# A change to a kernel

A Trainium2 kernel in raw Bass. Each change is traced through the code before it is run; then its result is given, and at the end why.

## The inputs

The reference program's inputs, by name, type and shape:

~~~text
x: float32 [8, 256, 128]
itok_B_0_7: int32 [8]
itok_B_0_3: int32 [8]
L0_cond_wi: float32 [512, 128]
L0_cond_wo: float32 [128, 512]
L0_cond_common_wi_a: float32 [16, 128]
L0_cond_common_wi_b: float32 [512, 16]
L0_cond_common_wo_a: float32 [16, 512]
L0_cond_common_wo_b: float32 [128, 16]
L0_cond_experts_wi_a: float32 [8, 16, 128]
L0_cond_experts_wi_b: float32 [8, 512, 16]
L0_cond_experts_wo_a: float32 [8, 16, 512]
L0_cond_experts_wo_b: float32 [8, 128, 16]
L0_ffn_Wg: float32 [4, 128, 4]
L0_ffn_bg: float32 [4, 4]
L0_ffn_W1: float32 [4, 128, 512]
L0_ffn_b1: float32 [4, 512]
L0_ffn_W2: float32 [4, 512, 128]
L0_ffn_b2: float32 [4, 128]
L1_cond_lora_A: float32 [4, 16, 128]
L1_cond_lora_B: float32 [4, 128, 16]
L1_cond_lang_embed: float32 [4, 128]
L1_ffn_w1_w: float32 [512, 128]
L1_ffn_w1_s: float32 [512]
L1_ffn_w2_w: float32 [512, 128]
L1_ffn_w2_s: float32 [512]
L1_ffn_h1_w: float32 [512, 512]
L1_ffn_h1_s: float32 [512]
L1_ffn_h2_w: float32 [512, 512]
L1_ffn_h2_s: float32 [512]
L1_ffn_w3_w: float32 [128, 512]
L1_ffn_w3_s: float32 [128]
~~~

## The kernel

This version passes the check below. Parts that the changes do not touch are left out, as marked.

~~~python
from contextlib import ExitStack
import concourse.bass as bass
from concourse import mybir
ACT = mybir.ActivationFunctionType
ALU = mybir.AluOpType
AX_X = mybir.AxisListType.X
F32 = mybir.dt.float32
F32R = mybir.dt.float32r
I32 = mybir.dt.int32
P = 128
BATCHES, SEQ, D = 8, 256, 128
TOKENS = BATCHES * SEQ
CHUNK = 512
CHUNKS = TOKENS // CHUNK
PER_CHUNK = CHUNK // SEQ
F = 512
FC = F // P
RANK = 16
LORA_EXPERTS, LANGS = 8, 4
COND_ALPHA = 2.0
EXPERTS, ROUNDS = 4, 4
STEPS = CHUNKS * EXPERTS
BLOCKS = CHUNK // P
EARLY = 6
AHEAD = 4
LORA_W = D + F + F + D
MOE_AT = {0: [0], 1: [1], 2: [2], 3: [3], 4: [4], 5: [5], 6: [6, 7]}
FFN_PIECES = 3 + 2 * FC
WARM = 11
RING = 6
MOE_PIECES = 2 * EXPERTS * F // F
V_B1, V_B2, V_S1, V_S2, V_H1, V_H2, V_S3, V_WG = 0, 16, 20, 24, 28, 32, 36, 37
V_N = V_WG + ROUNDS * EXPERTS
MERGES = 2 * BATCHES + 2
Y_COND = BATCHES
Y_MOE = Y_COND + ROUNDS * STEPS
ADD0 = 2
ADD_MOE = ADD0 + ROUNDS * STEPS
LO_MOE = 2 * ROUNDS * STEPS
Z_ALL = 2 * CHUNKS
GATE_OPS = 11
GATED, H1, H2, W3, PROJECT, MIXTURE = range(6)
FFN_UNITS = ([(GATED, 0, 0), (GATED, 0, 1), (MIXTURE, CHUNKS - 1, 0), (GATED, 0, 2), (GATED, 0, 3)]
             + [(GATED, c, f) for c in range(1, CHUNKS - 1) for f in range(FC)]
             + [(PROJECT, CHUNKS - 1, 0), (H1, 0, 0), (H1, 0, 1), (GATED, CHUNKS - 1, 0), (GATED, CHUNKS - 1, 1),
                (H1, 0, 2), (GATED, CHUNKS - 1, 2), (GATED, CHUNKS - 1, 3), (H1, 0, 3)]
             + [(H1, c, o) for c in range(1, CHUNKS) for o in range(FC)]
             + [(H2, 0, o) for o in range(FC)]
             + [u for c in range(1, CHUNKS) for u in [(H2, c, o) for o in range(FC)] + [(W3, c - 1, 0)]]
             + [(W3, CHUNKS - 1, 0)])
FFN_STAGES = ([(GATED, c) for c in range(CHUNKS - 1)] + [(PROJECT, CHUNKS - 1), (GATED, CHUNKS - 1)]
              + [(H1, c) for c in range(CHUNKS)] + [(H2, 0)]
              + [u for c in range(1, CHUNKS) for u in [(H2, c), (W3, c - 1)]] + [(W3, CHUNKS - 1)])
SLOTS = 5
def hidden_at(kind, c):
    return CHUNKS * kind + c
def wide_at(kind, c):
    return CHUNKS * (kind - H1) + c
def adaln_ffn(nc, x_t, batch_ids, cond_base, lora_all, lang_lora, lang_embed,
              moe_w, vecs, gate_bias, ffn_w, out_t):
    ctx = ExitStack()
    with ctx:
        def sb(name, shape, dt):
            return ctx.enter_context(nc.sbuf_tensor(name, shape, dt))
        def sem(name):
            return ctx.enter_context(nc.semaphore(name))
# ... lines 67 to 69 left out
        xlo = sb("xlo", [P, CHUNKS, CHUNK], F32R)
        moe_hi = sb("moe_hi", [P, 2, EXPERTS * F], F32R)
        moe_lo = sb("moe_lo", [P, 2, EXPERTS * F], F32R)
        ffn_hi = sb("ffn_hi", [P, FFN_PIECES, F], F32R)
        ffn_lo = sb("ffn_lo", [P, FFN_PIECES, F], F32R)
        lang_hi = sb("lang_hi", [P, BATCHES, D], F32R)
        lang_lo = sb("lang_lo", [P, BATCHES, D], F32R)
        hid_hi = sb("hid_hi", [P, 3, FC, CHUNK], F32R)
        hid_lo = sb("hid_lo", [P, 3, FC, CHUNK], F32R)
        act_out = sb("act_out", [P, 2, 2, CHUNK], F32)
        cw_all = sb("cw_all", [P, 2, EXPERTS, CHUNK], F32)
        prod = sb("prod", [P, 2, CHUNK], F32)
        stage = sb("stage", [P, RING * F], F32)
# ... lines 83 to 86 left out
        emb = sb("emb", [P, BATCHES], F32)
        gbias = sb("gbias", [P, ROUNDS * EXPERTS], F32)
        ids = sb("ids", [1, 2 * BATCHES], I32)
        ident = sb("ident", [P, P], F32)
# ... lines 91 to 96 left out
        wins = sb("wins", [P, BLOCKS, EXPERTS], F32)
        chosen = sb("chosen", [P, BLOCKS, EXPERTS], F32)
        top = sb("top", [P, BLOCKS], F32)
        below = sb("below", [P, BLOCKS, EXPERTS], F32)
        below_ch = sb("below_ch", [P, BLOCKS, EXPERTS], F32)
        second = sb("second", [P, BLOCKS], F32)
        half_gap = sb("half_gap", [P, BLOCKS, EXPERTS], F32)
        tanh_gap = sb("tanh_gap", [P, BLOCKS, EXPERTS], F32)
        cw_tok = sb("cw_tok", [P, EXPERTS, BLOCKS], F32)
        cw_row = sb("cw_row", [EXPERTS * BLOCKS, P], F32)
        cw_dram = nc.dram_tensor("cw_dram", [2, EXPERTS * CHUNK], F32).ap()
        base = cur[:, CHUNKS - 2:CHUNKS, :]
        lora = stage[:, 0:2 * LORA_W].rearrange("p (h n) -> p h n", h=2)
        lang_f = [at.rearrange("p h (b n) -> p (h b) n", n=2 * D) for at in (act_out[:, 0, :, :], prod[:])]
        merged = act_out[:, 1, :, :]
        mer_hi = ffn_hi[:, 0:2 * AHEAD, :].rearrange("p (b m) f -> p b m f", m=2)
        mer_lo = ffn_lo[:, 0:2 * AHEAD, :].rearrange("p (b m) f -> p b m f", m=2)
        moe_raw = cw_all[:].rearrange("p s e t -> p s (e t)")
        silu = stage[:, 0:FC * CHUNK].rearrange("p (f t) -> p f t", t=CHUNK)
        ffn_raw = stage[:].rearrange("p (i f) -> p i f", f=F)
        bank = ctx.enter_context(nc.psum_tensor("bank", [P, 8, CHUNK], F32))
        MERGE, GATE, LAST = 6, 7, 1
        x_in = [sem(f"x_in{c}") for c in range(CHUNKS)]
        ids_in, base_in, lang_in, small_in = (sem(n) for n in ("ids_in", "base_in", "lang_in", "small_in"))
        lora_in = [sem(f"lora_in{b}") for b in range(BATCHES)]
        moe_in = [sem(f"moe_in{i}") for i in range(4)]
        ffn_in = [sem(f"ffn_in{i}") for i in range(2)]
        const_done = sem("const_done")
        x0_hi, x0_split = sem("x0_hi"), sem("x0_split")
        merge_done = sem("merge_done")
        merge_free = sem("merge_free")
        mer_hi_done, mer_lo_done = sem("mer_hi_done"), sem("mer_lo_done")
        moe_hi_done, moe_lo_done = sem("moe_hi_done"), sem("moe_lo_done")
        cond_h_done = sem("cond_h_done")
        relu_hi, relu_lo = sem("relu_hi"), sem("relu_lo")
        cond_cur, cond_xhi = sem("cond_cur"), sem("cond_xhi")
        h_done = sem("h_done")
        g_done = sem("g_done")
        hi_done, lo_done = sem("hi_done"), sem("lo_done")
        y_done = sem("y_done")
        prod_done = sem("prod_done")
        add_done = sem("add_done")
        res_done = sem("res_done")
        xhi_done, xs_done = sem("xhi_done"), sem("xs_done")
        logit_done, gate_step, tanh_done = sem("logit_done"), sem("gate_step"), sem("tanh_done")
        cw_done, cw_turned, cw_copied, cw_stored = (
            sem(n) for n in ("cw_done", "cw_turned", "cw_copied", "cw_stored"))
        cw_ready = [sem(f"cw_ready{i}") for i in range(2)]
        ffn_hi_done, ffn_lo_done = sem("ffn_hi_done"), sem("ffn_lo_done")
        low_max_done, low_any_done = sem("low_max_done"), sem("low_any_done")
        proj_done, z_hi = sem("proj_done"), sem("z_hi")
        evac_done = sem("evac_done")
        gated_done, silu_done = sem("gated_done"), sem("silu_done")
        o_done, gelu_done = sem("o_done"), sem("gelu_done")
        low_done = [sem(f"low_done{i}") for i in range(2)]
        out_done = sem("out_done")
        block = ctx.enter_context(nc.Block())
        def lora_rows(b):
            return slice(32 * (b % 4), 32 * (b % 4) + 2 * RANK)
        def merge_bank(m):
            return GATE if m < EARLY and m % 2 == 1 else MERGE
        def project_bank(c):
            return LAST if c == CHUNKS - 1 else GATE
        def out_bank(c):
            return FC - 1 + FC * (c % 2)
        def l1_hidden(parts, mixture, t):
            if t % SLOTS < 3:
                return parts[:, t % SLOTS, :, :]
            return mixture[:, t % SLOTS - 3, :].rearrange("p (i t) -> p i t", t=CHUNK)
        def batch_cols(b):
            return slice(SEQ * (b % PER_CHUNK), SEQ * (b % PER_CHUNK) + SEQ)
        @block.sync
        def _(sp):
            sp.dma_start(ids[:], batch_ids).then_inc(ids_in, 16)
            sp.dma_start(x0[:, 0, :], x_t[:, 0:CHUNK]).then_inc(x_in[0], 16)
            sp.dma_start(base, cond_base).then_inc(base_in, 16)
            sp.wait_ge(ids_in, 16)
            for b in range(BATCHES):
                e = sp.value_load(ids[0:1, b:b + 1], min_val=0, max_val=LORA_EXPERTS - 1)
                sp.dma_start(lora[lora_rows(b), b // 4, :],
                             lora_all[bass.ds(e, 1), :, :].rearrange("e r n -> (e r) n")).then_inc(lora_in[b], 16)
                if b % 2 == 1 and b // 2 + 1 < CHUNKS:
                    c = b // 2 + 1
                    sp.dma_start(x0[:, c, :], x_t[:, c * CHUNK:(c + 1) * CHUNK]).then_inc(x_in[c], 16)
            sp.dma_start(vec[:], vecs).then_inc(small_in, 16)
            sp.dma_start(gbias[:], gate_bias.to_broadcast([P, ROUNDS * EXPERTS])).then_inc(small_in, 16)
            for b in range(BATCHES):
                e = sp.value_load(ids[0:1, BATCHES + b:BATCHES + b + 1], min_val=0, max_val=LANGS - 1)
# ... lines 185 to 188 left out
            def store_gate(slot, copied, read, stored):
                sp.wait_ge(cw_copied, copied)
                if read is not None:
                    sp.wait_ge(cw_ready[slot], read)
                sp.dma_start(cw_dram[slot:slot + 1, :].rearrange("s (r t) -> (s r) t", t=P), cw_row[:])\
                  .then_inc(cw_stored, 16)
                sp.wait_ge(cw_stored, stored)
            def broadcast_gate(slot):
                sp.dma_start(cw_all[:, slot, :, :].rearrange("p e t -> p (e t)"),
                             cw_dram[slot:slot + 1, :].to_broadcast([P, EXPERTS * CHUNK])).then_inc(cw_ready[slot], 16)
            for slot in range(2):
# ... lines 200 to 203 left out
            with sp.Fori(1, ROUNDS * CHUNKS // 2) as pair:
# ... lines 205 to 207 left out
                for slot, (copied, stored, gated) in enumerate(counts):
                    store_gate(slot, copied, read, stored)
                    sp.wait_ge(add_done, gated)
                    broadcast_gate(slot)
            for c in range(CHUNKS):
# ... lines 213 to 216 left out
        def _(pool):
            pool.memset(ident[:], 0.0).then_inc(const_done, 1)
            pool.memset(upper[:], 1.0).then_inc(const_done, 1)
            for i in range(EXPERTS):
                pool.memset(need[:, i:i + 1], 2.0 - i).then_inc(const_done, 1)
            pool.wait_ge(const_done, 2 + EXPERTS)
            pool.affine_select(out=ident[:], in_=ident[:], compare_op=ALU.not_equal, fill=1.0, base=0,
                               pattern=[[-1, P]], channel_multiplier=1).then_inc(const_done, 1)
            pool.affine_select(out=upper[:], in_=upper[:], compare_op=ALU.is_gt, fill=0.0, base=0,
                               pattern=[[-1, EXPERTS], [1, EXPERTS]], channel_multiplier=0).then_inc(const_done, 1)
            for b in range(-1, BATCHES):
                for m in range(2 * b + 5 if b >= 0 else 0, min(2 * b + 7, 2 * BATCHES)):
                    pool.wait_ge(mer_hi_done, m + 1)
                    pool.tensor_tensor(mer_lo[:, m // 2 % AHEAD, m % 2, :], merged[:, m % 2, :],
                                       mer_hi[:, m // 2 % AHEAD, m % 2, :].bitcast(F32), ALU.subtract)\
                        .then_inc(mer_lo_done, 1)
                for i in MOE_AT.get(b, ()):
                    piece = slice((i % EXPERTS) * F, (i % EXPERTS + 1) * F)
                    pool.wait_ge(moe_hi_done, i + 1)
                    pool.tensor_tensor(moe_lo[:, i // EXPERTS, piece], moe_raw[:, i // EXPERTS, piece],
                                       moe_hi[:, i // EXPERTS, piece].bitcast(F32), ALU.subtract)\
                        .then_inc(moe_lo_done, 1)
            def residual(c):
                pool.wait_ge(logit_done, CHUNKS * (ROUNDS - 1) + c + 1)
                pool.wait_ge(xs_done, CHUNKS * (ROUNDS - 1) + c + 1)
                pool.tensor_tensor(cur[:, c, :], cur[:, c, :], x0[:, c, :], ALU.add).then_inc(res_done, 1)
            pool.wait_ge(merge_done, MERGES)
            pool.dma_start(ffn_raw, ffn_w[:, 0:RING, :]).then_inc(ffn_in[0], 16)
            for c in range(CHUNKS - 1):
                residual(c)
            for i in range(FFN_PIECES):
                if i == 2:
                    residual(CHUNKS - 1)
                if i == FFN_PIECES - RING:
                    pool.wait_ge(ffn_lo_done, i)
                    pool.dma_start(ffn_raw[:, 0:i, :], ffn_w[:, RING:FFN_PIECES, :]).then_inc(ffn_in[1], 16)
                pool.wait_ge(ffn_hi_done, i + 1)
                pool.tensor_tensor(ffn_lo[:, i, :], ffn_raw[:, i % RING, :], ffn_hi[:, i, :].bitcast(F32),
                                   ALU.subtract).then_inc(ffn_lo_done, 1)
            pool.wait_ge(low_max_done, FFN_PIECES + 1)
            pool.partition_all_reduce(low_any[:], low_row[:], P, bass.bass_isa.ReduceOp.max).then_inc(low_any_done, 1)
            for c in range(CHUNKS):
                t = hidden_at(GATED, c)
                pool.wait_ge(hi_done, LO_MOE + 2 * t + 1)
                pool.tensor_tensor(l1_hidden(hid_lo, moe_lo, t)[:, 0:2, :], act_out[:, 0, :, :],
                                   l1_hidden(hid_hi, moe_hi, t)[:, 0:2, :].bitcast(F32), ALU.subtract)\
                    .then_inc(low_done[0], 1)
        @block.tensor
        def _(pe):
            def product(out, w_hi, w_lo, r_hi, r_lo, start, stop):
                pe.matmul(out, w_hi, r_hi, start=start, stop=False)
                mm = pe.matmul(out, w_hi, r_lo, start=False, stop=stop and w_lo is None)
                if w_lo is None:
                    return mm
                return pe.matmul(out, w_lo, r_hi, start=False, stop=stop)
            def merge(m):
                if m >= EARLY:
                    pe.wait_ge(merge_free, m)
                elif m >= 2:
                    pe.wait_ge(merge_free, m - 1)
                if m >= 2 * BATCHES:
                    pe.wait_ge(lang_in, 32 * BATCHES)
                    for j in range(4):
                        factors = lang_f[m - 2 * BATCHES][0:RANK, j, :]
                        mm = pe.matmul(bank[:, MERGE, j * D:(j + 1) * D], factors[:, 0:D], factors[:, D:2 * D],
                                       start=True, stop=True)
                    mm.then_inc(merge_done, 1)
                    return
                b, rows, half = m // 2, lora_rows(m // 2), m // 2 // 4
                pe.wait_ge(lora_in[b], 16)
                if m % 2 == 0:
                    pe.matmul(bank[:, merge_bank(m), :], lora[rows, half, 0:D], lora[rows, half, D:D + F],
                              start=True, stop=True).then_inc(merge_done, 1)
                else:
                    for fc in range(FC):
                        a = D + F + fc * P
# ... lines 293 to 295 left out
            def cond_hidden(b):
                pe.wait_ge(mer_lo_done, 2 * b + 1)
                pe.wait_ge(x0_split, b // PER_CHUNK + 1)
                if b >= 2:
                    pe.wait_ge(relu_lo, b - 1)
                cols = batch_cols(b)
                for f in range(FC):
                    w = slice(f * P, (f + 1) * P)
                    mm = product(bank[:, 2 * (b % 2) + f // 2, (f % 2) * SEQ:(f % 2 + 1) * SEQ],
                                 mer_hi[:, b % AHEAD, 0, w], mer_lo[:, b % AHEAD, 0, w],
                                 xhi[:, b // PER_CHUNK, cols], xlo[:, b // PER_CHUNK, cols], True, True)
                mm.then_inc(cond_h_done, 1)
            def cond_out(b):
                c = b // PER_CHUNK
                pe.wait_ge(mer_lo_done, 2 * b + 2)
                pe.wait_ge(relu_lo, b + 1)
                if c >= 2 and b % PER_CHUNK == 0:
                    pe.wait_ge(xs_done, c - 1)
                for fc in range(FC):
                    w = slice(fc * D, (fc + 1) * D)
                    r = slice((fc % 2) * SEQ, (fc % 2 + 1) * SEQ)
                    mm = product(bank[:, 4 + c % 2, batch_cols(b)], mer_hi[:, b % AHEAD, 1, w], mer_lo[:, b % AHEAD, 1, w],
                                 hid_hi[:, b % 2, fc // 2, r], hid_lo[:, b % 2, fc // 2, r], fc == 0, fc == FC - 1)
                mm.then_inc(y_done, 1)
            def logits(c, rnd):
                for t in range(BLOCKS):
                    mm = pe.matmul(bank[:, GATE, t * EXPERTS:(t + 1) * EXPERTS], cur[:, c, t * P:(t + 1) * P],
                                   vec[:, bass.ds(V_WG + EXPERTS * rnd, EXPERTS)], start=True, stop=True)
                mm.then_inc(logit_done, 1)
            def turn_gate(q):
                pe.wait_ge(cw_done, q + 1)
                pe.transpose(bank[0:EXPERTS * BLOCKS, GATE, P:2 * P], cw_tok[:].rearrange("p e t -> p (e t)"),
                             ident[:]).then_inc(cw_turned, 1)
            def expert_in(n, s, rnd):
                c, e = s // EXPERTS, s % EXPERTS
                if e == 0:
                    pe.wait_ge(xs_done, CHUNKS * rnd + c + 1)
                for f in range(FC):
                    if s != 0 or not isinstance(rnd, int) or rnd:
                        pe.wait_ge(g_done, FC * n + f - 3)
                    w = slice(e * F + f * P, e * F + (f + 1) * P)
                    product(bank[:, f, :], moe_hi[:, 0, w], moe_lo[:, 0, w], xhi[:, c, :], xlo[:, c, :],
                            True, True).then_inc(h_done, 1)
            def expert_out(n, s):
                e = s % EXPERTS
                pe.wait_ge(add_done, n + 1)
                for fc in range(FC):
                    if fc % 2 == 0:
                        pe.wait_ge(lo_done, 2 * n + fc // 2 + 1)
                    w = slice(e * F + fc * D, e * F + (fc + 1) * D)
                    mm = product(bank[:, 4 + s % 2, :], moe_hi[:, 1, w], moe_lo[:, 1, w],
                                 hid_hi[:, s % 2, fc, :], hid_lo[:, s % 2, fc, :], fc == 0, fc == FC - 1)
                mm.then_inc(y_done, 1)
            def project(c):
                pe.wait_ge(xs_done, CHUNKS * ROUNDS + c + 1)
                if c == 0:
                    pe.wait_ge(cw_copied, CHUNKS * ROUNDS)
                    pe.wait_ge(merge_free, MERGES)
                elif c < CHUNKS - 1:
                    pe.wait_ge(evac_done, 2 * c)
                else:
                    pe.wait_ge(add_done, ADD_MOE + FC * (c - 1) + LAST // 2 + 1)
                for j in range(PER_CHUNK):
                    b, t = PER_CHUNK * c + j, slice(j * SEQ, (j + 1) * SEQ)
# ... lines 360 to 362 left out
            def round_steps(rnd, last):
                for s in range(STEPS):
                    n = STEPS * rnd + s
                    if s < STEPS - 1:
                        expert_in(n + 1, s + 1, rnd)
                    elif not last:
                        expert_in(n + 1, 0, rnd + 1)
                    c = s // EXPERTS - 1
                    if s == 1:
                        pe.wait_ge(add_done, ADD0 + STEPS * rnd)
                        pe.wait_ge(cw_copied, CHUNKS * rnd + CHUNKS - 1)
                        logits(CHUNKS - 1, rnd)
                    elif s % EXPERTS == 1:
                        if last:
                            project(c)
                        else:
                            pe.wait_ge(add_done, ADD0 + n - 1)
                            pe.wait_ge(cw_copied, CHUNKS * (rnd + 1) + c)
                            logits(c, rnd + 1)
                    if last and s == STEPS - 1:
                        return
                    if last and s == STEPS - 2:
                        pe.wait_ge(low_any_done, 1)
                        pe.reg_load(inexact, low_any[0:1, 0:1].bitcast(I32))
                    expert_out(n, s)
                    if s == 3:
                        turn_gate(CHUNKS * rnd + CHUNKS - 1)
                    elif s % EXPERTS == 3 and not last:
                        turn_gate(CHUNKS * (rnd + 1) + c)
            inexact = pe.alloc_register("inexact")
            pe.wait_ge(const_done, 4 + EXPERTS)
            for i in range(WARM):
                pe.matmul(bank[:, GATE, 0:P], ident[:], ident[:], start=True, stop=True)
            for m in range(EARLY - 1):
                merge(m)
            cond_hidden(0)
            merge(EARLY - 1)
            for b in range(BATCHES):
# ... lines 401 to 404 left out
                    turn_gate(c - 1)
                if 2 * b + 6 < MERGES:
                    merge(2 * b + 6)
                cond_out(b)
                if b % 2 == 0 and c >= 0:
                    if c == 0:
                        pe.wait_ge(small_in, 32)
                    else:
                        pe.wait_ge(cw_copied, c)
                    pe.wait_ge(cond_cur, c + 1)
                    logits(c, 0)
                if 2 * b + 7 < MERGES:
                    merge(2 * b + 7)
            pe.wait_ge(moe_lo_done, MOE_PIECES)
            pe.wait_ge(relu_lo, BATCHES)
            expert_in(0, 0, 0)
            turn_gate(CHUNKS - 2)
            with pe.Fori(0, ROUNDS - 1) as rnd:
                round_steps(rnd, False)
            round_steps(ROUNDS - 1, True)
            def gated(c, f, w_lo):
                at = 2 * f
                if c == 0:
                    if f == 0:
                        pe.wait_ge(evac_done, Z_ALL - 2)
                    if f < 2:
                        pe.wait_ge(g_done, FC * (ROUNDS * STEPS - 1) + 2 * f + 2)
                    elif f == 2:
                        pe.wait_ge(add_done, ADD_MOE)
                elif c < CHUNKS - 1:
                    pe.wait_ge(add_done, ADD_MOE + FC * (c - 1) + f + 1)
                else:
                    at = FC + 2 * (f % 2)
                    if f == 0:
                        pe.wait_ge(evac_done, Z_ALL)
                    pe.wait_ge(add_done, ADD_MOE + FC * c + f - 1)
                w = slice(f * P, (f + 1) * P)
                product(bank[:, at, :], ffn_hi[:, 0, w], w_lo and ffn_lo[:, 0, w], xhi[:, c, :], xlo[:, c, :], True, True)
                product(bank[:, at + 1, :], ffn_hi[:, 1, w], w_lo and ffn_lo[:, 1, w], xhi[:, c, :], xlo[:, c, :],
                        True, True).then_inc(gated_done, 1)
            def contract(out, piece, w, t, w_lo):
                for i in range(FC):
                    if i % 2 == 0:
                        pe.wait_ge(low_done[i // 2], t + 1)
                    at, cols = piece(i, w)
                    mm = product(out, ffn_hi[:, at, cols], w_lo and ffn_lo[:, at, cols],
                                 l1_hidden(hid_hi, moe_hi, t)[:, i, :], l1_hidden(hid_lo, moe_lo, t)[:, i, :],
                                 i == 0, i == FC - 1)
                return mm
            def wide(kind, c, o, w_lo):
                at = wide_at(kind, c)
                if at == 0:
                    pe.wait_ge(add_done, ADD_MOE + FC * (CHUNKS - 2) + o // 2 + 1)
                    if o == LAST:
                        pe.wait_ge(evac_done, Z_ALL)
                elif at == 1:
                    pe.wait_ge(add_done, ADD_MOE + FC * (CHUNKS - 1) + 2 + o // 2 + 1)
                else:
                    pe.wait_ge(gelu_done, FC * (at - 2) + o + 1)
                    if o == FC - 1 and kind == H2 and c >= 2:
                        pe.wait_ge(evac_done, Z_ALL + c - 1)
                first = 2 + FC * (kind - H1)
                contract(bank[:, o + FC * (at % 2), :], lambda i, w: (first + i, w), slice(o * P, (o + 1) * P),
                         hidden_at(kind - 1, c), w_lo).then_inc(o_done, 1)
            def narrow(c, w_lo):
                pe.wait_ge(gelu_done, FC * wide_at(H2, c) + FC)
                contract(bank[:, out_bank(c), :], lambda i, w: (FFN_PIECES - 1, slice(i * P, (i + 1) * P)), None,
                         hidden_at(H2, c), w_lo).then_inc(y_done, 1)
            def ffn(w_lo):
                for kind, c, i in FFN_UNITS:
                    if kind == PROJECT:
                        project(c)
                    elif kind == MIXTURE:
                        expert_out(ROUNDS * STEPS - 1, STEPS - 1)
                    elif kind == GATED:
                        gated(c, i, w_lo)
                    elif kind == W3:
                        narrow(c, w_lo)
                    else:
                        wide(kind, c, i, w_lo)
# ... lines 485 to 489 left out
        def _(act):
            def merged_high(m):
                if m >= 2 * BATCHES:
                    act.wait_ge(merge_done, m + 1)
                    half = m - 2 * BATCHES
                    act.activation(lang_hi[:, 4 * half:4 * half + 4, :].rearrange("p b d -> p (b d)"),
                                   bank[:, MERGE, :], ACT.Copy).then_inc(mer_hi_done, 1)
                    return
                b = m // 2
                act.wait_ge(merge_free, m + 1)
                if b >= AHEAD:
                    act.wait_ge(cond_h_done if m % 2 == 0 else y_done, b - AHEAD + 1)
                act.activation(mer_hi[:, b % AHEAD, m % 2, :], merged[:, m % 2, :], ACT.Copy).then_inc(mer_hi_done, 1)
            def tanh_gate(q):
                act.wait_ge(gate_step, GATE_OPS * q + GATE_OPS)
                act.activation(tanh_gap[:], half_gap[:], ACT.Tanh).then_inc(tanh_done, 1)
            def copy_gate(q, first):
                act.wait_ge(cw_turned, q + 1)
                if not first:
                    act.wait_ge(cw_stored, 16 * q)
                act.activation(cw_row[:], bank[0:EXPERTS * BLOCKS, GATE, P:2 * P], ACT.Copy, scale=0.5)\
                   .then_inc(cw_copied, 1)
            def hidden(n, s, first=False):
                e = s % EXPERTS
                for f in range(FC):
                    if f % 2 == 0 and not first:
                        act.wait_ge(lo_done, 2 * n + f // 2 - 1)
                    act.wait_ge(h_done, FC * n + f + 1)
                    act.activation(act_out[:, f // 2, f % 2, :], bank[:, f, :], ACT.Gelu_apprx_tanh,
                                   bias=vec[:, V_B1 + e * FC + f:V_B1 + e * FC + f + 1]).then_inc(g_done, 1)
                    if f % 2 == 1:
                        if f == 1:
                            act.wait_ge(y_done, Y_COND if first else n + Y_COND - 1)
                        act.wait_ge(g_done, FC * n + f + 1)
                        act.activation(hid_hi[:, s % 2, f - 1:f + 1, :], act_out[:, f // 2, :, :], ACT.Copy)\
                           .then_inc(hi_done, 1)
            def project_high(c):
                act.wait_ge(proj_done, c + 1)
                for j in range(PER_CHUNK):
                    b, t = PER_CHUNK * c + j, slice(j * SEQ, (j + 1) * SEQ)
                    act.activation(xhi[:, c, t], bank[:, project_bank(c), t], ACT.Identity, bias=emb[:, b:b + 1])\
                       .then_inc(z_hi, 1)
            def round_steps(rnd, last):
                for s in range(STEPS):
                    n = STEPS * rnd + s
                    if s <= EXPERTS:
                        if s % EXPERTS == 0:
                            copy_gate(CHUNKS * rnd + CHUNKS - 2 + s // EXPERTS, False)
                    elif s % EXPERTS == 0 and not last:
                        copy_gate(CHUNKS * (rnd + 1) + s // EXPERTS - 2, False)
                    if s < STEPS - 1:
                        hidden(n + 1, s + 1)
                    elif not last:
                        hidden(n + 1, 0)
                    c = s // EXPERTS - 1
                    if s == 2:
                        tanh_gate(CHUNKS * rnd + CHUNKS - 1)
                    elif s % EXPERTS == 1 and s > 1 and last:
                        project_high(c)
                    elif s % EXPERTS == 2 and not last:
                        tanh_gate(CHUNKS * (rnd + 1) + c)
                    if last and s < FFN_PIECES:
                        act.wait_ge(ffn_in[s // RING], 16)
                        act.activation(ffn_hi[:, s, :], ffn_raw[:, s % RING, :], ACT.Copy).then_inc(ffn_hi_done, 1)
            def relu_high(b):
                act.wait_ge(cond_h_done, b + 1)
                if b >= 2:
                    act.wait_ge(y_done, b - 1)
                act.activation(hid_hi[:, b % 2, 0:2, :], bank[:, 2 * (b % 2):2 * (b % 2) + 2, :], ACT.Relu)\
                   .then_inc(relu_hi, 1)
            def conditioned(c):
                act.wait_ge(y_done, PER_CHUNK * (c + 1))
                if c >= CHUNKS - 2:
                    act.wait_ge(merge_free, 2 * BATCHES)
                act.activation(cur[:, c, :], bank[:, 4 + c % 2, :], ACT.Copy).then_inc(cond_cur, 1)
                act.activation(xhi[:, c, :], bank[:, 4 + c % 2, :], ACT.Copy).then_inc(cond_xhi, 1)
            act.wait_ge(const_done, 2 + EXPERTS)
            act.activation(low_any[0:1, :], need[0:1, 0:1], ACT.Gelu_apprx_tanh)
# ... lines 568 to 573 left out
            for b in range(BATCHES):
# ... lines 575 to 579 left out
                if b % 2 == 0 and c + 2 < CHUNKS:
                    act.wait_ge(x_in[c + 2], 16)
                    act.activation(xhi[:, c + 2, :], x0[:, c + 2, :], ACT.Copy).then_inc(x0_hi, 1)
                if b + 1 < BATCHES:
                    relu_high(b + 1)
                if b % 2 == 0 and c >= 1:
                    copy_gate(c - 1, c == 1)
                if 2 * b + 6 < MERGES:
                    merged_high(2 * b + 6)
                for i in MOE_AT.get(b, ()):
                    piece = slice((i % EXPERTS) * F, (i % EXPERTS + 1) * F)
                    act.wait_ge(moe_in[i // 2], 16)
                    act.activation(moe_hi[:, i // EXPERTS, piece], moe_raw[:, i // EXPERTS, piece], ACT.Copy)\
                       .then_inc(moe_hi_done, 1)
                if b % 2 == 1 and b >= 3:
                    tanh_gate(c)
            conditioned(CHUNKS - 1)
            act.wait_ge(mer_lo_done, 2 * BATCHES)
            hidden(0, 0, True)
            with act.Fori(0, ROUNDS - 1) as rnd:
                round_steps(rnd, False)
            round_steps(ROUNDS - 1, True)
            def high(t, pr, done, count):
                if pr == 0 and t < 2:
                    act.wait_ge(y_done, Y_MOE - 1 + t)
                act.wait_ge(done, count)
                act.activation(l1_hidden(hid_hi, moe_hi, t)[:, 2 * pr:2 * pr + 2, :], act_out[:, pr, :, :], ACT.Copy)\
                   .then_inc(hi_done, 1)
            for kind, c in FFN_STAGES:
                if kind == PROJECT:
                    project_high(c)
                elif kind == GATED:
                    t = hidden_at(kind, c)
                    if c == 0:
                        act.wait_ge(ffn_lo_done, FFN_PIECES)
                    for f in range(FC):
                        act.wait_ge(gated_done, FC * c + f + 1)
                        if c >= 1:
                            act.wait_ge(add_done, ADD_MOE + FC * (c - 1) + f + 1)
                        at = 2 * f if c < CHUNKS - 1 else FC + 2 * (f % 2)
                        act.activation(silu[:, f, :], bank[:, at, :], ACT.Silu,
                                       scale=vec[:, V_S1 + f:V_S1 + f + 1]).then_inc(silu_done, 1)
                        if f == 1 and 1 <= c < CHUNKS - 1:
                            high(t - 1, 1, add_done, ADD_MOE + FC * c)
                        elif f == 2:
                            high(t, 0, add_done, ADD_MOE + FC * c + 2)
                    if c >= CHUNKS - 2:
                        high(t, 1, add_done, ADD_MOE + FC * c + FC)
                elif kind < W3:
                    t, at, v = hidden_at(kind, c), wide_at(kind, c), V_H1 if kind == H1 else V_H2
                    for o in range(FC):
                        act.wait_ge(o_done, FC * at + o + 1)
                        if o % 2 == 0:
                            act.wait_ge(low_done[o // 2], t)
                        act.activation(act_out[:, o // 2, o % 2, :], bank[:, o + FC * (at % 2), :], ACT.Gelu,
                                       scale=vec[:, v + o:v + o + 1]).then_inc(gelu_done, 1)
                        if o % 2 == 1:
                            high(t, o // 2, gelu_done, FC * at + o + 1)
        @block.vector
        def _(dve):
            def x0_low(c):
                dve.wait_ge(x0_hi, c + 1)
                dve.tensor_tensor(xlo[:, c, :], x0[:, c, :], xhi[:, c, :].bitcast(F32), ALU.subtract)\
                   .then_inc(x0_split, 1)
            def merged_sum(m):
                if m >= 2 * BATCHES:
                    half = m - 2 * BATCHES
                    dve.wait_ge(mer_hi_done, m + 1)
                    pick = slice(4 * half, 4 * half + 4)
                    dve.tensor_tensor(lang_lo[:, pick, :].rearrange("p b d -> p (b d)"), bank[:, MERGE, :],
                                      lang_hi[:, pick, :].rearrange("p b d -> p (b d)").bitcast(F32),
                                      ALU.subtract).then_inc(merge_free, 1)
                    return
                b = m // 2
                if m == 0:
# ... lines 655 to 660 left out
            def gate_scores(c, rnd):
# ... lines 662 to 665 left out
                dve.tensor_tensor(logit[:], bank[:, GATE, 0:BLOCKS * EXPERTS].rearrange("p (t e) -> p t e", e=EXPERTS),
                                  gbias[:, bass.ds(EXPERTS * rnd, EXPERTS)].unsqueeze(1)
                                  .to_broadcast([P, BLOCKS, EXPERTS]), ALU.add).then_inc(gate_step, 1)
                dve.wait_ge(gate_step, at + 1)
                dve.tensor_tensor(beats[:], logit[:].unsqueeze(3).to_broadcast(shape),
                                  logit[:].unsqueeze(2).to_broadcast(shape), ALU.is_ge).then_inc(gate_step, 1)
                dve.tensor_reduce(top[:], logit[:], AX_X, ALU.max).then_inc(gate_step, 1)
                dve.wait_ge(gate_step, at + 2)
                dve.tensor_tensor(beats_up[:].rearrange("p t i j -> p t (i j)"),
                                  beats[:].rearrange("p t i j -> p t (i j)"),
                                  upper[:].rearrange("p i j -> p (i j)").unsqueeze(1)
                                  .to_broadcast([P, BLOCKS, EXPERTS * EXPERTS]), ALU.mult).then_inc(gate_step, 1)
                dve.wait_ge(gate_step, at + 3)
                dve.tensor_tensor(below[:], logit[:], top[:].unsqueeze(2).to_broadcast([P, BLOCKS, EXPERTS]),
                                  ALU.subtract).then_inc(gate_step, 1)
                dve.wait_ge(gate_step, at + 4)
                dve.tensor_tensor(net[:], beats_up[:], beats_up[:].rearrange("p t i j -> p t j i"),
                                  ALU.subtract).then_inc(gate_step, 1)
                dve.wait_ge(gate_step, at + 6)
                dve.tensor_reduce(wins[:], net[:], AX_X, ALU.add).then_inc(gate_step, 1)
                dve.wait_ge(gate_step, at + 7)
                dve.tensor_tensor(chosen[:], wins[:], need[:].unsqueeze(1).to_broadcast([P, BLOCKS, EXPERTS]),
                                  ALU.is_ge).then_inc(gate_step, 1)
                dve.wait_ge(gate_step, at + 8)
                dve.tensor_tensor(below_ch[:], below[:], chosen[:], ALU.mult).then_inc(gate_step, 1)
                dve.wait_ge(gate_step, at + 9)
                dve.tensor_reduce(second[:], below_ch[:], AX_X, ALU.add).then_inc(gate_step, 1)
                dve.wait_ge(gate_step, at + 10)
                dve.scalar_tensor_tensor(half_gap[:], second[:].unsqueeze(2).to_broadcast([P, BLOCKS, EXPERTS]),
                                         -0.5, below[:], ALU.mult, ALU.add).then_inc(gate_step, 1)
            def gate_weights(q):
                dve.wait_ge(tanh_done, q + 1)
                dve.scalar_tensor_tensor(cw_tok[:].rearrange("p e t -> p t e"), tanh_gap[:], 1.0, chosen[:],
                                         ALU.add, ALU.mult).then_inc(cw_done, 1)
            def hidden_low(n, s):
                for pr in range(2):
                    dve.wait_ge(hi_done, 2 * n + pr + 1)
                    dve.tensor_tensor(hid_lo[:, s % 2, 2 * pr:2 * pr + 2, :], act_out[:, pr, :, :],
                                      hid_hi[:, s % 2, 2 * pr:2 * pr + 2, :].bitcast(F32), ALU.subtract)\
                       .then_inc(lo_done, 1)
            def round_steps(rnd, last):
                for s in range(STEPS):
                    n, c, e = STEPS * rnd + s, s // EXPERTS, s % EXPERTS
                    if s == 3:
                        gate_weights(CHUNKS * rnd + CHUNKS - 1)
                    elif s % EXPERTS == 3 and not last:
                        gate_weights(CHUNKS * (rnd + 1) + c - 1)
                    if s < STEPS - 1:
                        hidden_low(n + 1, s + 1)
                    elif not last:
                        hidden_low(n + 1, 0)
                    if last and e == 1 and c >= 1:
                        project_low(c - 1)
                    if e == 0:
                        dve.wait_ge(cw_ready[c % 2], 16 * (2 * rnd + c // 2 + 1))
                    dve.wait_ge(y_done, Y_COND + n + 1)
                    dve.wait_ge(add_done, n + 1)
                    dve.scalar_tensor_tensor(prod[:, s % 2, :], bank[:, 4 + s % 2, :], vec[:, V_B2 + e:V_B2 + e + 1],
                                             cw_all[:, c % 2, e, :], ALU.add, ALU.mult).then_inc(prod_done, 1)
                    dve.wait_ge(prod_done, n + 1)
                    dve.wait_ge(add_done, ADD0 + n)
                    if last and e == 0:
                        dve.wait_ge(res_done, c + 1)
                    dve.tensor_tensor(cur[:, c, :], cur[:, c, :], prod[:, s % 2, :], ALU.add).then_inc(add_done, 1)
                    if s == 1:
                        gate_scores(CHUNKS - 1, rnd)
                    elif s % EXPERTS == 1 and not last:
                        gate_scores(c - 1, rnd + 1)
                    if last and 1 <= s <= FFN_PIECES:
                        dve.wait_ge(ffn_lo_done, s)
                        dve.tensor_reduce(low_max[:, s - 1:s], ffn_lo[:, s - 1, :].bitcast(F32), AX_X, ALU.max,
                                          apply_absolute_value=True).then_inc(low_max_done, 1)
                    elif last and s == FFN_PIECES + 1:
                        dve.wait_ge(low_max_done, FFN_PIECES)
                        dve.tensor_reduce(low_row[:], low_max[:], AX_X, ALU.max).then_inc(low_max_done, 1)
                    if e == EXPERTS - 1:
                        split_cur(rnd, c)
            def split_cur(rnd, c):
                dve.wait_ge(add_done, ADD0 + STEPS * rnd + EXPERTS * c + EXPERTS)
                dve.tensor_copy(xhi[:, c, :], cur[:, c, :]).then_inc(xhi_done, 1)
                dve.wait_ge(xhi_done, CHUNKS * rnd + c + 1)
                dve.tensor_tensor(xlo[:, c, :], cur[:, c, :], xhi[:, c, :].bitcast(F32), ALU.subtract)\
                   .then_inc(xs_done, 1)
            def project_low(c):
                dve.wait_ge(z_hi, PER_CHUNK * c + PER_CHUNK)
                for j in range(PER_CHUNK):
                    b, t = PER_CHUNK * c + j, slice(j * SEQ, (j + 1) * SEQ)
                    dve.scalar_tensor_tensor(xlo[:, c, t], bank[:, project_bank(c), t], emb[:, b:b + 1],
                                             xhi[:, c, t].bitcast(F32), ALU.add, ALU.subtract).then_inc(evac_done, 1)
            def conditioned_low(c):
                dve.wait_ge(cond_cur, c + 1)
                dve.wait_ge(cond_xhi, c + 1)
                dve.tensor_tensor(xlo[:, c, :], bank[:, 4 + c % 2, :], xhi[:, c, :].bitcast(F32), ALU.subtract)\
                   .then_inc(xs_done, 1)
            def relu_low(b):
                dve.wait_ge(relu_hi, b + 1)
                dve.scalar_tensor_tensor(hid_lo[:, b % 2, 0:2, :], bank[:, 2 * (b % 2):2 * (b % 2) + 2, :], 0.0,
                                         hid_hi[:, b % 2, 0:2, :].bitcast(F32), ALU.max, ALU.subtract)\
                   .then_inc(relu_lo, 1)
# ... lines 765 to 779 left out
                if 2 * b + 6 < MERGES:
                    merged_sum(2 * b + 6)
                if b + 1 < BATCHES:
                    relu_low(b + 1)
                if b % 2 == 1 and c >= 0:
                    gate_weights(c)
                if b % 2 == 0:
                    if c >= 0:
                        conditioned_low(c)
                    if c + 2 < CHUNKS:
                        x0_low(c + 2)
            conditioned_low(CHUNKS - 1)
            dve.wait_ge(xs_done, CHUNKS)
            for i in range(2):
                dve.memset(prod[:, i, :], 0.0).then_inc(add_done, 1)
            hidden_low(0, 0)
            with dve.Fori(0, ROUNDS - 1) as rnd:
                round_steps(rnd, False)
            round_steps(ROUNDS - 1, True)
            def stage_low(t, pr):
                dve.wait_ge(hi_done, LO_MOE + 2 * t + pr + 1)
                dve.tensor_tensor(l1_hidden(hid_lo, moe_lo, t)[:, 2 * pr:2 * pr + 2, :], act_out[:, pr, :, :],
                                  l1_hidden(hid_hi, moe_hi, t)[:, 2 * pr:2 * pr + 2, :].bitcast(F32), ALU.subtract)\
                   .then_inc(low_done[pr], 1)
            for kind, c in FFN_STAGES:
                if kind == PROJECT:
                    project_low(c)
                elif kind == W3:
                    dve.wait_ge(y_done, Y_MOE + c + 1)
                    dve.scalar_tensor_tensor(x0[:, c, :], bank[:, out_bank(c), :], vec[:, V_S3:V_S3 + 1], cur[:, c, :],
                                             ALU.mult, ALU.add).then_inc(evac_done, 1)
                else:
                    t = hidden_at(kind, c)
                    if kind == GATED:
                        for f in range(FC):
                            if f == 2 and 1 <= c < CHUNKS - 1:
                                stage_low(t - 1, 1)
                            dve.wait_ge(silu_done, FC * c + f + 1)
                            if c == 0:
                                dve.wait_ge(lo_done, LO_MOE)
                            elif f % 2 == 0:
                                dve.wait_ge(low_done[f // 2], t)
                            at = 2 * f if c < CHUNKS - 1 else FC + 2 * (f % 2)
                            dve.scalar_tensor_tensor(act_out[:, f // 2, f % 2, :], bank[:, at + 1, :],
                                                     vec[:, V_S2 + f:V_S2 + f + 1], silu[:, f, :],
                                                     ALU.mult, ALU.mult).then_inc(add_done, 1)
                        if c >= CHUNKS - 2:
                            stage_low(t, 1)
                    else:
                        for pr in range(2):
                            stage_low(t, pr)
def kernel(**inputs):
    import numpy as np
    import concourse.bacc as bacc
    from concourse.bass_utils import run_bass_kernel_spmd
    a = {k: np.asarray(v) for k, v in inputs.items()}
    def down(w):
        return w.T.reshape(-1, P, w.shape[0]).transpose(1, 0, 2)
    def cols(v):
        return v.reshape(-1, P).T
    def factors(ia, ib, oa, ob):
        return np.concatenate([ia, np.swapaxes(ib, -1, -2), oa, np.swapaxes(ob, -1, -2)], axis=-1)
    c, f, g = "L0_cond_", "L0_ffn_", "L1_ffn_"
    common, expert = (factors(*(a[f"{c}{kind}_{w}"] for w in ("wi_a", "wi_b", "wo_a", "wo_b")))
                      for kind in ("common", "experts"))
    arrays = {
# ... lines 846 to 853 left out
        "vecs": np.concatenate([cols(a[f + "b1"]), cols(a[f + "b2"]), cols(a[g + "w1_s"]), cols(a[g + "w2_s"]),
                                cols(a[g + "h1_s"]), cols(a[g + "h2_s"]), cols(a[g + "w3_s"]),
                                a[f + "Wg"].transpose(1, 0, 2).reshape(P, ROUNDS * EXPERTS)], axis=1),
        "gate_bias": a[f + "bg"].reshape(1, ROUNDS * EXPERTS),
        "ffn_w": np.concatenate([a[g + "w1_w"].T[:, None, :], a[g + "w2_w"].T[:, None, :], down(a[g + "h1_w"]),
                                 down(a[g + "h2_w"]), down(a[g + "w3_w"]).reshape(P, 1, F)], axis=1),
# ... lines 860 to 862 left out
    args = [nc.dram_tensor(k, v.shape, mybir.dt.from_np(v.dtype), kind="ExternalInput").ap()
            for k, v in arrays.items()]
    out = nc.dram_tensor("out_t", (P, TOKENS), F32, kind="ExternalOutput").ap()
# ... lines 866 to 869 left out
~~~

## The check

Each version is built for the chip and then run in the instruction-level simulator with its race detector on. The run must end, and the outputs must be finite and agree with the reference within bounds. A version can fail by a data race, a semaphore race, a deadlock, NaN or inf, wrong values, a read of memory that it has not written, or a refusal by the build. The simulator fills memory that was never written with NaN and refuses most reads of bytes that still belong to an earlier tile.

## Change 1, to the kernel above

~~~diff
--- before.py
+++ after.py
@@ -40,9 +40,9 @@
 Z_ALL = 2 * CHUNKS
 GATE_OPS = 11
 GATED, H1, H2, W3, PROJECT, MIXTURE = range(6)
-FFN_UNITS = ([(GATED, 0, 0), (GATED, 0, 1), (MIXTURE, CHUNKS - 1, 0), (GATED, 0, 2), (GATED, 0, 3)]
+FFN_UNITS = ([(GATED, 0, 0), (GATED, 0, 1), (GATED, 0, 2), (MIXTURE, CHUNKS - 1, 0), (GATED, 0, 3)]
              + [(GATED, c, f) for c in range(1, CHUNKS - 1) for f in range(FC)]
-             + [(PROJECT, CHUNKS - 1, 0), (H1, 0, 0), (H1, 0, 1), (GATED, CHUNKS - 1, 0), (GATED, CHUNKS - 1, 1),
+             + [(H1, 0, 0), (PROJECT, CHUNKS - 1, 0), (H1, 0, 1), (GATED, CHUNKS - 1, 0), (GATED, CHUNKS - 1, 1),
                 (H1, 0, 2), (GATED, CHUNKS - 1, 2), (GATED, CHUNKS - 1, 3), (H1, 0, 3)]
              + [(H1, c, o) for c in range(1, CHUNKS) for o in range(FC)]
              + [(H2, 0, o) for o in range(FC)]
@@ -115,7 +115,7 @@
         silu = stage[:, 0:FC * CHUNK].rearrange("p (f t) -> p f t", t=CHUNK)
         ffn_raw = stage[:].rearrange("p (i f) -> p i f", f=F)
         bank = ctx.enter_context(nc.psum_tensor("bank", [P, 8, CHUNK], F32))
-        MERGE, GATE, LAST = 6, 7, 1
+        MERGE, GATE, LAST = 6, 7, 3
         x_in = [sem(f"x_in{c}") for c in range(CHUNKS)]
         ids_in, base_in, lang_in, small_in = (sem(n) for n in ("ids_in", "base_in", "lang_in", "small_in"))
         lora_in = [sem(f"lora_in{b}") for b in range(BATCHES)]
@@ -157,8 +157,12 @@
             return GATE if m < EARLY and m % 2 == 1 else MERGE
         def project_bank(c):
             return LAST if c == CHUNKS - 1 else GATE
+        def gated_bank(c, f):
+            return (0, 2, 6, 4)[f] if c < CHUNKS - 1 else FC + 2 * (f % 2)
         def out_bank(c):
             return FC - 1 + FC * (c % 2)
+        def unsplit(t):
+            return cw_all[:, t % 2, :, :] if t < CHUNKS else act_out[:].rearrange("p a b t -> p (a b) t")
         def l1_hidden(parts, mixture, t):
             if t % SLOTS < 3:
                 return parts[:, t % SLOTS, :, :]
@@ -258,7 +262,7 @@
             for c in range(CHUNKS):
                 t = hidden_at(GATED, c)
                 pool.wait_ge(hi_done, LO_MOE + 2 * t + 1)
-                pool.tensor_tensor(l1_hidden(hid_lo, moe_lo, t)[:, 0:2, :], act_out[:, 0, :, :],
+                pool.tensor_tensor(l1_hidden(hid_lo, moe_lo, t)[:, 0:2, :], unsplit(t)[:, 0:2, :],
                                    l1_hidden(hid_hi, moe_hi, t)[:, 0:2, :].bitcast(F32), ALU.subtract)\
                     .then_inc(low_done[0], 1)
         @block.tensor
@@ -423,21 +427,20 @@
                 round_steps(rnd, False)
             round_steps(ROUNDS - 1, True)
             def gated(c, f, w_lo):
-                at = 2 * f
+                at = gated_bank(c, f)
                 if c == 0:
                     if f == 0:
                         pe.wait_ge(evac_done, Z_ALL - 2)
                     if f < 2:
                         pe.wait_ge(g_done, FC * (ROUNDS * STEPS - 1) + 2 * f + 2)
-                    elif f == 2:
-                        pe.wait_ge(add_done, ADD_MOE)
+                    elif f == 3:
+                        pe.wait_ge(prod_done, ROUNDS * STEPS)
                 elif c < CHUNKS - 1:
                     pe.wait_ge(add_done, ADD_MOE + FC * (c - 1) + f + 1)
                 else:
-                    at = FC + 2 * (f % 2)
                     if f == 0:
                         pe.wait_ge(evac_done, Z_ALL)
-                    pe.wait_ge(add_done, ADD_MOE + FC * c + f - 1)
+                    pe.wait_ge(add_done, ADD_MOE + (FC * c if f == 0 else FC * c - 1 if f == 1 else FC * c + f - 1))
                 w = slice(f * P, (f + 1) * P)
                 product(bank[:, at, :], ffn_hi[:, 0, w], w_lo and ffn_lo[:, 0, w], xhi[:, c, :], xlo[:, c, :], True, True)
                 product(bank[:, at + 1, :], ffn_hi[:, 1, w], w_lo and ffn_lo[:, 1, w], xhi[:, c, :], xlo[:, c, :],
@@ -603,7 +606,8 @@
                 if pr == 0 and t < 2:
                     act.wait_ge(y_done, Y_MOE - 1 + t)
                 act.wait_ge(done, count)
-                act.activation(l1_hidden(hid_hi, moe_hi, t)[:, 2 * pr:2 * pr + 2, :], act_out[:, pr, :, :], ACT.Copy)\
+                act.activation(l1_hidden(hid_hi, moe_hi, t)[:, 2 * pr:2 * pr + 2, :], unsplit(t)[:, 2 * pr:2 * pr + 2, :],
+                               ACT.Copy)\
                    .then_inc(hi_done, 1)
             for kind, c in FFN_STAGES:
                 if kind == PROJECT:
@@ -616,8 +620,7 @@
                         act.wait_ge(gated_done, FC * c + f + 1)
                         if c >= 1:
                             act.wait_ge(add_done, ADD_MOE + FC * (c - 1) + f + 1)
-                        at = 2 * f if c < CHUNKS - 1 else FC + 2 * (f % 2)
-                        act.activation(silu[:, f, :], bank[:, at, :], ACT.Silu,
+                        act.activation(silu[:, f, :], bank[:, gated_bank(c, f), :], ACT.Silu,
                                        scale=vec[:, V_S1 + f:V_S1 + f + 1]).then_inc(silu_done, 1)
                         if f == 1 and 1 <= c < CHUNKS - 1:
                             high(t - 1, 1, add_done, ADD_MOE + FC * c)
@@ -798,7 +801,7 @@
             round_steps(ROUNDS - 1, True)
             def stage_low(t, pr):
                 dve.wait_ge(hi_done, LO_MOE + 2 * t + pr + 1)
-                dve.tensor_tensor(l1_hidden(hid_lo, moe_lo, t)[:, 2 * pr:2 * pr + 2, :], act_out[:, pr, :, :],
+                dve.tensor_tensor(l1_hidden(hid_lo, moe_lo, t)[:, 2 * pr:2 * pr + 2, :], unsplit(t)[:, 2 * pr:2 * pr + 2, :],
                                   l1_hidden(hid_hi, moe_hi, t)[:, 2 * pr:2 * pr + 2, :].bitcast(F32), ALU.subtract)\
                    .then_inc(low_done[pr], 1)
             for kind, c in FFN_STAGES:
@@ -815,12 +818,9 @@
                             if f == 2 and 1 <= c < CHUNKS - 1:
                                 stage_low(t - 1, 1)
                             dve.wait_ge(silu_done, FC * c + f + 1)
-                            if c == 0:
-                                dve.wait_ge(lo_done, LO_MOE)
-                            elif f % 2 == 0:
-                                dve.wait_ge(low_done[f // 2], t)
-                            at = 2 * f if c < CHUNKS - 1 else FC + 2 * (f % 2)
-                            dve.scalar_tensor_tensor(act_out[:, f // 2, f % 2, :], bank[:, at + 1, :],
+                            if c >= 2 and f % 2 == 0:
+                                dve.wait_ge(low_done[f // 2], t - 1)
+                                dve.scalar_tensor_tensor(unsplit(t)[:, f, :], bank[:, gated_bank(c, f) + 1, :],
                                                      vec[:, V_S2 + f:V_S2 + f + 1], silu[:, f, :],
                                                      ALU.mult, ALU.mult).then_inc(add_done, 1)
                         if c >= CHUNKS - 2:
~~~

### Trace

Step 1. The diff in order.
- `FFN_UNITS`: MIXTURE moves behind (GATED,0,2); (H1,0,0) moves ahead of PROJECT of chunk 3.
- `LAST` 1 -> 3: PSUM bank of project(3), its wait on `add_done`, and the `o == LAST` test in `wide`.
- `gated_bank(c, f)`: banks 0, 2, 6, 4 for c < 3, else 4 or 6. `unsplit(t)`: `cw_all` slot t % 2 for t < 4, else `act_out`.
- Pool: the low part of pair 0 reads `unsplit(t)`.
- PE `gated`: new bank, wait on `prod_done` at f == 3, new `add_done` counts for c == 3.
- ACT `high` and the Silu: `unsplit(t)` and `gated_bank`.
- DVE `stage_low`: `unsplit(t)`.
- DVE GATED loop: waits on `lo_done` and `low_done` replaced by `if c >= 2 and f % 2 == 0:`; the `scalar_tensor_tensor` that increments `add_done` changes its operands and its indentation.

Step 2. Constants. STEPS = 16, ROUNDS * STEPS = 64, ADD_MOE = 2 + 64 = 66, LO_MOE = 128, Y_MOE = 8 + 64 = 72, Z_ALL = 8.

Step 3. Do the banks of gated(0, f) have free owners? PE first waits `evac_done` >= 6.
- f=0 writes banks 0, 1 after `g_done` >= 4*63 + 2 = 254, so Gelu has read both. f=1 writes 2, 3 after `g_done` >= 256.
- f=2 writes banks 6, 7 with no wait of its own. Bank 7 was last used by project(2). Its DVE reads are covered by `evac_done` >= 6, and its ACT reads by the `z_hi` wait in front of those. Bank 6 held merges; project(0) already waited `merge_free` >= MERGES, and for the language merges the DVE increment follows `mer_hi_done`, so both readers are closed.
- f=3 writes banks 4, 5. Step 62 of the mixture used bank 4 and step 63 bank 5. `pe.wait_ge(prod_done, ROUNDS * STEPS)` waits for 64, after both DVE reads. MIXTURE is issued on PE before f=3, so this wait can be met.

Step 4. Does moving MIXTURE behind gated(0,2) block anything? `expert_out(63, 15)` waits `add_done` >= 64 and `lo_done` >= 127, then 128. These come from DVE's steps 61 and 62, neither of which needs a GATED unit. It closes.

Step 5. Bank 3 for project(3): the wait is 66 + 4*2 + 3//2 + 1 = 76, meaning that gated product (2,1), which reads bank 3, has finished. By the intended count of one increment per f, that frees the bank. The preceding H1(0,0) waits for 75, which frees banks 0 and 1, and writes bank 0. H1(0,3) waits `evac_done` >= 8 because LAST is 3. For c == 3, f=0 waits 78 (banks 4, 5 last read at (2,3)) and f=1 waits 77 (banks 6, 7 last read at (2,2)). f=2 waits 79 and f=3 waits 80, each the product that used the same pair. The counts agree, provided that every (c, f) gives one increment.

Step 6. The new home of the product. `cw_all[:, 0]` is last read as a gate weight at c=2 of the last round, slot 1 at c=3. The last such read is awaited by `dve.wait_ge(prod_done, n + 1)` before DVE goes on, so overwriting both slots after the mixture is ordered. Shape: `unsplit(t)[:, f, :]` is [P, 512], like the PSUM operand and `silu[:, f, :]`. For t >= 4, `act_out` rearranged "p a b t -> p (a b) t" gives four rows of 512. GpSimd reads SBUF only. The operands are legal.

Step 7. Does every (c, f) give one increment of `add_done`? The code after the change reads:
`if c >= 2 and f % 2 == 0:`
`    dve.wait_ge(low_done[f // 2], t - 1)`
`    dve.scalar_tensor_tensor(unsplit(t)[:, f, :], ...).then_inc(add_done, 1)`
The instruction stands at 32 columns, the same as the wait and one level below `dve.wait_ge(silu_done, ...)` at 28. It is therefore the body of the `if`. The continuation lines are inside parentheses, so their columns do not matter to Python and the file parses.
- c=0, f=0..3: condition false, no product, no increment.
- c=1, f=0..3: the same.
- c=2 and c=3: only f=0 and f=2 would run, giving 4 increments in all where 16 are expected.
Could another engine raise `add_done`? The printed increments are DVE's two memsets, the 64 mixture sums and this instruction. After the mixture the value is 66, and nothing for c=0 raises it.

Step 8. Following each engine from the value 66.
- ACT, GATED c=0: after `ffn_lo_done` it runs Silu f=0, 1, 2 (`gated_done` 1, 2, 3). At f=2 it calls `high(0, 0, add_done, ADD_MOE + 2)`. The wait on `y_done` >= 71 is met; then `act.wait_ge(done, count)` needs 68, and 66 is all there is. ACT stops there, with `silu_done` = 3.
- DVE, c=0: passes `silu_done` >= 1, 2, 3 and stops at `silu_done` >= 4, since the fourth Silu is behind ACT's stopped wait.
- PE: issues gated (0,0), (0,1), (0,2), MIXTURE, (0,3), then gated(1,0) waits `add_done` >= 66 + 0 + 0 + 1 = 67. It stops.
- Pool: waits `hi_done` >= 129 for t=0; the last mixture split leaves 128. It stops.
Even if DVE passed, c=1 adds nothing, and c=2 needs PE's units of chunk 1, which need 67. No order of events helps.

Step 9. Could a race or an unwritten read be met before the stop? Skipping the products removes the writes to `cw_all` for c=0. No `high` or `stage_low` gets to read there, because both stand behind the stopped waits. Silu writes `stage` only after `ffn_lo_done` reaches FFN_PIECES, so Pool's reads of the raw weights are over. The removed `lo_done` wait guarded `act_out`, which this chunk no longer writes. PE's extra early units are ordered by Step 3. No earlier fault appears.

Step 10. The left-out line ranges do not bear on this count. The `ffn` function is printed, and whichever weight branch is taken issues the same `wait_ge` calls.

Step 11. Weighing. The bank moves and the new buffer hold by their counts. The one certain fault is the product drawn into the `if`, which leaves `add_done` at 66 while ACT needs 68 and PE needs 67. It happens on every schedule, before any wrong number could reach the output. The forecast is a hang.

Verdict before the run: it deadlocks (chance of passing: 2 in 100).

### Result

The version deadlocked.

~~~text
DeadlockException: Deadlock detected!
simulate(): machine quiescent with 46 timeline(s) still parked — deadlock:
  core 0 I-2226: parked on SemWait { wait: SyncWait { sync_type: semaphore, id: 142, ant_name: Some("add_done"), wait_mode: sem_ge_imm, wait_value: Some(67), wait_reg: None }, receive_overhead_ns: 29 }
  core 0 I-2247: parked on Device
~~~

## Trying a fix

Steps 7 and 8 already found this fault: I-2226, parked on `add_done` for 67, is the tensor engine's wait in gated(1, 0). The repair must restore one increment per (c, f), so only the product leaves the `if`; the `low_done` wait stays in it.

~~~diff
--- before.py
+++ after.py
@@ -821,5 +821,5 @@
                             if c >= 2 and f % 2 == 0:
                                 dve.wait_ge(low_done[f // 2], t - 1)
-                                dve.scalar_tensor_tensor(unsplit(t)[:, f, :], bank[:, gated_bank(c, f) + 1, :],
+                            dve.scalar_tensor_tensor(unsplit(t)[:, f, :], bank[:, gated_bank(c, f) + 1, :],
                                                      vec[:, V_S2 + f:V_S2 + f + 1], silu[:, f, :],
                                                      ALU.mult, ALU.mult).then_inc(add_done, 1)
~~~

Sixteen products now raise `add_done` from 66 to 82, which meets 67, 68 and the later bank counts. The risk is reuse of `cw_all`: chunk c overwrites the slot of chunk c - 2, and `low_done` >= t - 1 covers exactly that chunk's split, for each pair. `act_out` is first rewritten at t = 4, after `y_done` >= 72 has closed the mixture's last reads. The banks hold by Steps 3 and 5, so a pass is likely. Chance of passing: 94 in 100.

The patched version passed the check.

The run confirms that no wait starves and that the simulator found no race or wrong value; the patched version was not run on a chip. The patch cures the fault: every product is computed again, and nothing of the change is given up. The `low_done` wait keeps its condition, so no order is added. The code shows no other place in need of mending.

## Why change 1 failed

The deciding rule is that a wait for a count can be met only if the instructions that raise it are issued: one increment for each product that the count includes. It comes from the code. Before the change, the `if` and `elif` held only waits, and the product stood outside them, so every (c, f) issued it whatever the branch.

A chip would also hang (not run): the Trainium skill's page on debugging hangs lists unsatisfiable semaphore waits as a cause.

The trace in hindsight. The forecast of the hang was right, for the right cause. Step 7 decided it by reading the column of the instruction, and Step 8 followed the shortage to each engine; both hold. The pass of the patched version supports Steps 3 to 6 on banks and on the new home in `cw_all` under the simulator. The trace did not work through the reuse of a `cw_all` slot under `low_done` >= t - 1; the try's forecast did, and the pass agrees with it. No deciding step rested on left-out lines.

To carry over. When a change replaces waits in front of an instruction with a conditional wait, check by column that the instruction itself stayed outside the `if`, then count its semaphore increments per trip against the first wait that needs them.
